# A change to a kernel

A Trainium2 kernel in raw Bass. Each change is traced through the code before it is run; then its result is given, and at the end why.

## The inputs

From the reference program:

~~~python
kernel_name = 'mk_xattn_ffn_d1_seqx_r8_b5b2c8'
~~~

The reference program's inputs, by name, type and shape:

~~~text
x: float32 [8, 128, 512]
ctx_4096: float32 [8, 128, 512]
pos_BxS2: int32 [8, 128]
mask_BxSxS2_ik0: int32 [8, 128, 128]
L0_xattn_Wq: float32 [512, 4096]
L0_xattn_Wk: float32 [512, 1024]
L0_xattn_Wv: float32 [512, 1024]
L0_xattn_Wo: float32 [4096, 512]
L0_ffn_router_weight: float32 [64, 512]
L0_ffn_router_bias: float32 [64]
L0_ffn_expert_bias: float32 [64, 512]
~~~

## The kernel

This version passes the check below. Parts that the changes do not touch are left out, as marked.

~~~python
from contextlib import ExitStack
import numpy as np
import concourse.bass as bass
from concourse import mybir
F32 = mybir.dt.float32
F32R = mybir.dt.float32r
BF16 = mybir.dt.bfloat16
I32 = mybir.dt.int32
ALU = mybir.AluOpType
ACT = mybir.ActivationFunctionType
X_AXIS = mybir.AxisListType.X
B, S, E = 8, 128, 512
KV, GH, D = 8, 4, 128
NX, TOP = 64, 8
MAX_POS, THETA = 512, 10000.0
EPS = 1e-5
SCALE = float(D) ** -0.5
MASKED = -(2.0**100)
P = 128
W = 512
C = E // P
T = B * S
HALF = D // 2
HB = W // S
NH = T // W
KB = KV // GH
STEPS = KV * B
QT = KV * NH * GH
AHEAD = 7
FIRST = 2
U_K = 0
U_V = U_K + KV * NH
U_Q = U_V + KB * B
X_AFTER = 5
KEYS = [(0, 0), (1, 0), (0, 1), (1, 1)] + [(g, half) for g in range(2, KV) for half in range(NH)]
RA, RB = 2, 4
A_Q = KV
B_O = KB * C
FF = 4
WK = 4
def xattn_ffn(nc, x, ctx, pos, mask, rope, wq, wk, wv, wo, router, router_bias, expert_bias, out):
    with ExitStack() as stack:
        kib = 1024
        base = -(-nc.sbuf_base // 32) * 32
        def at(name, cols, dt, offset, parts=P):
            return nc.alloc_sbuf_tensor_at(name, [parts] + cols, dt, offset=base + int(offset * kib))
        def bank(name):
            return stack.enter_context(nc.psum_tensor(name, [P, W], F32))
        def sem(name):
            return stack.enter_context(nc.semaphore(name))
        xT_hi = at("xT_hi", [C, T], F32R, 0)
        xT_lo = at("xT_lo", [C, T], F32R, 16)
        resid = at("resid", [B, E], F32, 32)
        cosT = at("cosT", [T], F32, 48)
        sinT = at("sinT", [T], F32, 52)
        mask_bias = at("mask_bias", [B, S], BF16, 56)
        kT = at("kT", [KV, T], F32, 58)
        values = at("values", [B, KV * D], F32, 90)
        table = at("table", [B, 2 * D], F32, 90)
        mask_in = at("mask_in", [B, S], I32, 98)
        ctx_in = at("ctx_in", [C, T], F32, 74)
        ff_x = at("ff_x", [FF, E], F32, 58)
        ff_xT = at("ff_xT", [E], F32, 66)
# ... lines 64 to 68 left out
        ff_keptT = at("ff_keptT", [S], F32, 73, NX)
        wv_hi = [at("wv0_hi", [C, W], F32R, 122), at("wv1_hi", [C, W], F32R, 138)]
        wv_lo = [at("wv0_lo", [C, W], F32R, 130), at("wv1_lo", [C, W], F32R, 146)]
        wq_hi = at("wq_hi", [GH, C, D], F32R, 122)
        wq_lo = at("wq_lo", [GH, C, D], F32R, 130)
        wk_hi = at("wk_hi", [WK, C, D], F32R, 138)
        wk_lo = at("wk_lo", [WK, C, D], F32R, 146)
        qT = at("qT", [2, GH, W], F32, 138)
        ctxT_hi = at("ctxT_hi", [C, T], F32R, 154)
        ctxT_lo = at("ctxT_lo", [C, T], F32R, 170)
        wo_hi = at("wo_hi", [GH, E], F32R, 154)
# ... lines 80 to 87 left out
        ring_a = at("ring_a", [RA, W], F32, 186)
        ring_b = at("ring_b", [RB, W], F32, 190)
        rot = at("rot", [2, W], F32, 198)
        x_norm = at("x_norm", [2, E], F32, 198)
        ident = at("ident", [P], F32, 202)
        routerT = at("routerT", [C, NX], F32, 202.5)
        ebias = at("ebias", [E], F32, 203.5, NX)
        ones = at("ones", [P], F32, 206.75, 1)
        rbias = at("rbias", [NX], F32, 205.5, 1)
# ... lines 97 to 100 left out
        x_stats = at("x_stats", [B, 6], F32, 206)
        x_mv = at("x_mv", [B, 2], F32, 206.1875)
        x_var = at("x_var", [B], F32, 206.25)
        x_rstd = at("x_rstd", [B], F32, 206.28125)
        power = at("power", [B], F32, 206.3125)
# ... lines 106 to 119 left out
        proj = [bank("proj0"), bank("proj1")]
        score = [bank("score0"), bank("score1")]
        probT = bank("probT")
        attnT = bank("attnT")
        outp = [bank("outp0"), bank("outp1")]
        key_banks = proj + outp
        table_bank = [score[0], score[1], probT, attnT]
        mixes = [[(proj[1], slice(0, E))]] * (B - 2) + [[(score[1], slice(0, E))],
                                                        [(score[0], slice(0, E // 2)), (probT, slice(E // 2, E))]]
        x_bank = [probT, attnT]
# ... lines 130 to 136 left out
        dma_router = sem("dma_router")
        dma_ffn = sem("dma_ffn")
        dma_out = [sem("dma_out0"), sem("dma_out1")]
        ident_done = sem("ident_done")
        ones_done = sem("ones_done")
        power_done = sem("power_done")
        pos_wrapped = sem("pos_wrapped")
        pos_summed = sem("pos_summed")
        pos_done = sem("pos_done")
        x_counted = sem("x_counted")
        x_averaged = sem("x_averaged")
        var_done = sem("var_done")
        rstd_done = sem("rstd_done")
        norm_done = sem("norm_done")
        mask_done = sem("mask_done")
        table_ps = sem("table_ps")
        table_done = sem("table_done")
        proj_done = sem("proj_done")
        ctx_hi = sem("ctx_hi")
        ctx_lo = sem("ctx_lo")
        x_ps = sem("x_ps")
        x_hi = sem("x_hi")
        x_lo = sem("x_lo")
        proj_free = sem("proj_free")
        rot_done = sem("rot_done")
        sin_done = sem("sin_done")
        rope_done = sem("rope_done")
        a_hi = sem("a_hi")
        a_lo = sem("a_lo")
        b_hi = sem("b_hi")
        b_lo = sem("b_lo")
# ... lines 168 to 203 left out
        f_added = sem("f_added")
        f_out = sem("f_out")
        def projection_bank(u):
            return key_banks[u % len(key_banks)] if u < U_V else proj[u % 2]
        block = stack.enter_context(nc.Block())
        def wait_ring(eng, sems, r, ring):
            r0, g, per = r if isinstance(r, tuple) else (r, 0, 0)
            eng.wait_ge(sems[r0 % ring], 16 * (r0 // ring + 1) + g * (16 * per // ring))
        def heads(tile):
            return tile.rearrange("p (h k) -> p h k", h=GH)
        def chunks(tile):
            return tile.rearrange("p (c k) -> p c k", c=C)
        @block.sync
        def _(sp):
            def load_wo(g, h):
                sp.wait_ge(b_lo, B_O - RB + h + 1 + g * GH)
                sp.dma_start(ring_b[:, h, :], wo[bass.ds(g * (GH * D) + h * D, D), :]).then_inc(dma_b[h % RB], 16)
            def load_wq(g, h):
                sp.wait_ge(a_lo, A_Q - RA + h + 1 + g * GH)
                sp.dma_start(ring_a[:, h % RA, :], wq[bass.ds(g * (GH * P) + h * P, P), :]).then_inc(dma_a[h % RA], 16)
            def load_wv(i):
                half, c = i // C, i % C
                sp.dma_start(ring_b[:, i % RB, :], wv[c * P:(c + 1) * P, half * W:(half + 1) * W]).then_inc(dma_b[i % RB], 16)
            for half in range(NH):
                sp.dma_start(ring_a[:, half, :], wk[half]).then_inc(dma_a[half], 16)
                for c in range(C):
                    cols = slice(half * W, (half + 1) * W)
                    sp.dma_start(ctx_in[:, c, cols], ctx[c * P:(c + 1) * P, cols]).then_inc(dma_ctx[half * C + c], 16)
            for r in range(RA, KV):
                sp.wait_ge(a_lo, r - RA + 1)
                sp.dma_start(ring_a[:, r % RA, :], wk[r]).then_inc(dma_a[r % RA], 16)
                if r == RA + 1:
                    sp.wait_ge(dma_table[B - 1], 16)
                    for half in range(NH):
                        rows = slice(half * HB, (half + 1) * HB)
                        sp.dma_start(resid[:, rows, :], x[rows].rearrange("b s e -> s b e")).then_inc(dma_x[half], 16)
                if r == RA + 2:
                    sp.dma_start(mask_in[:, :, :], mask).then_inc(dma_mask, 16)
                    sp.dma_start(routerT[:, :, :], router).then_inc(dma_router, 16)
                    sp.dma_start(ebias[:, :], expert_bias).then_inc(dma_ffn, 16)
                    sp.dma_start(rbias[:, :], router_bias.unsqueeze(0)).then_inc(dma_ffn, 16)
                if r == RA + 3:
                    for i in range(RB):
                        load_wv(i)
            for i in range(RB, KB * C):
                sp.wait_ge(b_lo, i - RB + 1)
                load_wv(i)
            load_wq(0, 0)
            load_wq(0, 1)
            for h in range(GH):
                load_wo(0, h)
            load_wq(0, 2)
            load_wq(0, 3)
            load_wq(1, 0)
            load_wq(1, 1)
            def stream(g):
                for h in range(GH):
                    load_wo(g + 1, h)
                load_wq(g + 1, 2)
                load_wq(g + 1, 3)
# ... lines 264 to 268 left out
            for b in range(B):
                for i, (_, cols) in enumerate(mixes[b]):
                    sp.wait_ge(f_out, b + i + 1)
                    sp.dma_start(out[b, :, cols], ff_out[:, b % 2, cols]).then_inc(dma_out[b % 2], 16)
            for i, stored in enumerate(dma_out):
                sp.wait_ge(stored, 16 * sum(len(mixes[b]) for b in range(i, B, 2)))
        @block.gpsimd
        def _(pool):
            def rotate(k, half):
                k0, g, per = k
                pool.wait_ge(rot_done, k0 + 1 + g * per)
                pool.tensor_tensor(rot[:, k0 % 2, :], rot[:, k0 % 2, :], sinT[:, half * W:(half + 1) * W],
                                   ALU.mult).then_inc(sin_done, 1)
            def lo_a(dst, hi, slot, count):
                pool.wait_ge(a_hi, count)
                pool.tensor_tensor(dst, chunks(ring_a[:, slot, :]), hi.bitcast(F32), ALU.subtract).then_inc(a_lo, 1)
            def lo_b(dst, hi, slot, count):
                pool.wait_ge(b_hi, count)
                pool.tensor_tensor(dst, ring_b[:, slot, :], hi.bitcast(F32), ALU.subtract).then_inc(b_lo, 1)
            pool.memset(ident[:, :], 0.0).then_inc(ident_done, 1)
            pool.memset(power[:, :], -0.5).then_inc(power_done, 1)
            pool.memset(ones[:, :], 1.0).then_inc(ones_done, 1)
            pool.wait_ge(ident_done, 1)
            pool.affine_select(out=ident[:, :], in_=ident[:, :], compare_op=ALU.not_equal, fill=1.0, base=0,
                               pattern=[[-1, P]], channel_multiplier=1).then_inc(ident_done, 1)
            pool.wait_ge(pos_done, 1)
            for b in range(B):
                pool.indirect_dma_start(table[:, b, :], None, rope,
                                        bass.IndirectOffsetOnAxis(ap=pos_idx[:, b:b + 1], axis=0),
                                        bounds_check=MAX_POS - 1).then_inc(dma_table[b], 16)
            for k, (g, half) in enumerate(KEYS):
                if g == 0:
                    pool.wait_ge(table_done, 2 * (half + 1))
                rotate((k, 0, 0), half)
                if k % NH == NH - 1:
                    i = k // NH
                    if i + 2 < KV:
                        lo_a(wk_lo[:, (i + 2) % WK], wk_hi[:, (i + 2) % WK], i % RA, i + 3)
                    if 3 <= i < 3 + C:
                        lo_b(wv_lo[0][:, i - 3, :], wv_hi[0][:, i - 3, :], (i - 3) % RB, i - 2)
            pool.wait_ge(power_done, 1)
            pool.wait_ge(var_done, 1)
            pool.tensor_tensor(x_rstd[:, :], x_var[:, :], power[:, :], ALU.pow).then_inc(rstd_done, 1)
            for i in range(C, 2 * C):
                lo_b(wv_lo[1][:, i - C, :], wv_hi[1][:, i - C, :], i % RB, i + 1)
            for h in range(GH):
                lo_a(wq_lo[:, h], wq_hi[:, h], h % RA, A_Q + h + 1)
            def soften(p, count):
                pool.wait_ge(rsum_done, count)
                pool.tensor_tensor(probs[:, p], probs[:, p], rsum[:, p, :].unsqueeze(2).broadcast_to([P, GH, S]),
                                   ALU.mult).then_inc(soft_done, 1)
            def lo_v(g, b, first):
                n = b + g * B
                pool.wait_ge(vhi_done, n + 1)
                if not (first and b < 2):
                    pool.wait_ge(pv_done, n - 1)
                pool.tensor_tensor(v_lo[:, b % 2, :], values[:, b, bass.ds(g * D, D)], v_hi[:, b % 2, :].bitcast(F32),
                                   ALU.subtract).then_inc(vlo_done, 1)
            for j in range(AHEAD):
                rotate((KV * NH + j, 0, 0), j // GH % NH)
# ... lines 329 to 351 left out
            def ffn(b):
                if b >= 3:
                    ffn_add(b - 3)
                if 1 <= b < B + 1:
                    ffn_rstd(b - 1)
            def ffn_rstd(b):
                pool.wait_ge(f_var, b + 1)
                if b >= 1:
                    pool.wait_ge(f_x, b)
                pool.tensor_tensor(ff_rstd[:, :], ff_var[:, :], power[:, 0:1], ALU.pow).then_inc(f_rstd, 1)
            def ffn_add(b):
                pool.wait_ge(f_scaled, b + 1)
                pool.tensor_tensor(resid[:, b, :], ff_x[:, b % FF, :], resid[:, b, :], ALU.add).then_inc(f_added, 1)
# ... lines 365 to 374 left out
        def _(act):
            def swap_halves(u, k):
                u0, k0, g, per = u[0], k, u[1], u[2]
                bank = projection_bank(u0)
                act.wait_ge(proj_done, u0 + 1 + g * per)
                if k0 >= 2:
                    act.wait_ge(rope_done, k0 - 1 + g * per)
                act.activation(rot[0:HALF, k0 % 2, :], bank[HALF:P, :], ACT.Copy)
                act.activation(rot[HALF:P, k0 % 2, :], bank[0:HALF, :], ACT.Copy).then_inc(rot_done, 1)
            def hi_a(dst, slot):
                act.activation(dst, chunks(ring_a[:, slot, :]), ACT.Copy).then_inc(a_hi, 1)
            def hi_b(dst, slot):
                act.activation(dst, ring_b[:, slot, :], ACT.Copy).then_inc(b_hi, 1)
            def hi_x(b):
                act.wait_ge(x_ps, b + 1)
                act.activation(xT_hi[:, :, b * S:(b + 1) * S], chunks(x_bank[b % 2][:, :]), ACT.Copy).then_inc(x_hi, 1)
            act.dma_start(pos_in[:, :], pos).then_inc(dma_pos, 16)
            act.wait_ge(power_done, 1)
            act.activation(warm[:, :], power[:, 0:1], ACT.Exp)
            def copy_table(half):
                for kind, dst in enumerate((cosT, sinT)):
                    i = 2 * half + kind
                    act.wait_ge(table_ps, i + 1)
                    act.activation(dst[:, half * W:(half + 1) * W], table_bank[i][:, :], ACT.Copy).then_inc(table_done, 1)
            for half in range(NH):
                wait_ring(act, dma_a, half, RA)
                hi_a(wk_hi[:, half], half)
                for c in range(C):
                    cols = slice(half * W, (half + 1) * W)
                    act.wait_ge(dma_ctx[half * C + c], 16)
                    act.activation(ctxT_hi[:, c, cols], ctx_in[:, c, cols], ACT.Copy).then_inc(ctx_hi, 1)
            for k in range(KV * NH):
                swap_halves((U_K + k, 0, 0), k)
                if 1 <= k <= NH:
                    copy_table(k - 1)
                if k % NH == NH - 1:
                    i = k // NH
                    if i + 2 < KV:
                        wait_ring(act, dma_a, i + 2, RA)
                        hi_a(wk_hi[:, (i + 2) % WK], i % RA)
                    if 3 <= i < 3 + C:
                        wait_ring(act, dma_b, i - 3, RB)
                        hi_b(wv_hi[0][:, i - 3, :], (i - 3) % RB)
            for i in range(C, 2 * C):
                wait_ring(act, dma_b, i, RB)
                hi_b(wv_hi[1][:, i - C, :], i % RB)
            for b in range(B - GH):
                hi_x(b)
            act.wait_ge(proj_done, U_V + B)
            for h in range(GH):
                wait_ring(act, dma_a, A_Q + h, RA)
                hi_a(wq_hi[:, h], h % RA)
                hi_x(B - GH + h)
            def exps(p, count, first=False):
                act.wait_ge(max_done, count)
                if not first:
                    act.wait_ge(pt_done, count - FIRST)
                for h in range(GH):
                    last = act.activation(probs[:, p, h, :], heads(score[p][:, :])[:, h, :], ACT.Exp,
                                          bias=negmax[:, p, h:h + 1], accum_out=sums[:, p, h:h + 1])
                last.then_inc(exp_done, 1)
            def hi_v(g, b, first):
                if not (first and b < 2):
                    act.wait_ge(pv_done, b + g * B - 1)
                act.activation(v_hi[:, b % 2, :], values[:, b, bass.ds(g * D, D)], ACT.Copy).then_inc(vhi_done, 1)
            def hi_p(n, first):
                act.wait_ge(pt_done, n + 1)
                if not first:
                    act.wait_ge(pv_done, n)
                act.activation(pT_hi[:, :], probT[:, :], ACT.Copy).then_inc(pt_hi, 1)
            def hi_wo(g, h):
                wait_ring(act, dma_b, (B_O + h, g, GH), RB)
                hi_b(wo_hi[:, h, :], h)
# ... lines 448 to 496 left out
            def ffn_xT(b):
                act.wait_ge(f_xT, b + 1)
                if b >= 1:
                    act.wait_ge(f_logit, b)
                act.activation(ff_xT[:, :], proj[0][:, :], ACT.Copy).then_inc(f_xTs, 1)
            def ffn_scale(b):
                act.wait_ge(f_wsum, b + 1)
                act.activation(ff_x[:, b % FF, :], ff_x[:, b % FF, :], ACT.Copy,
                               scale=ff_wsum[:, b % 2:b % 2 + 1]).then_inc(f_scaled, 1)
            def ffn_exp(b):
                act.wait_ge(f_max, b + 1)
                if b >= 1:
                    act.wait_ge(f_prob, b)
                act.activation(ff_exp[:, :], proj[0][:, 0:NX], ACT.Exp, bias=ff_negmax[:, :],
                               accum_out=ff_sum[:, :]).then_inc(f_exp, 1)
            def ffn_kept(b):
                act.wait_ge(f_keptT, b + 1)
                if b >= 1:
                    act.wait_ge(f_mix, b)
                act.activation(ff_keptT[:, :], mixes[b][0][0][0:NX, 0:S], ACT.Copy).then_inc(f_keptTs, 1)
# ... lines 517 to 532 left out
        def _(dve):
            def times_cos(u, k, g, per, dst, half):
                dve.wait_ge(rot_done, k + 1 + g * per)
                dve.tensor_tensor(dst, projection_bank(u)[:, :], cosT[:, half * W:(half + 1) * W],
                                  ALU.mult).then_inc(proj_free, 1)
            def add_rotated(u, k, g, per, dst):
                dve.wait_ge(sin_done, k + 1 + g * per)
                dve.wait_ge(proj_free, u + 1 + g * per)
                dve.tensor_tensor(dst, dst, rot[:, k % 2, :], ALU.add).then_inc(rope_done, 1)
            dve.wait_ge(dma_pos, 16)
            dve.tensor_scalar(pos_wrap[:, :], pos_in[:, :], 0.0, float(MAX_POS), ALU.is_lt, ALU.mult).then_inc(pos_wrapped, 1)
            dve.wait_ge(pos_wrapped, 1)
            dve.tensor_tensor(pos_sum[:, :], pos_in[:, :], pos_wrap[:, :], ALU.add).then_inc(pos_summed, 1)
            dve.wait_ge(pos_summed, 1)
            dve.tensor_scalar(pos_idx[:, :], pos_sum[:, :], 0.0, float(MAX_POS - 1), ALU.max, ALU.min).then_inc(pos_done, 1)
            for half in range(NH):
                dve.wait_ge(a_hi, half + 1)
                dve.tensor_tensor(wk_lo[:, half], chunks(ring_a[:, half, :]), wk_hi[:, half].bitcast(F32), ALU.subtract).then_inc(a_lo, 1)
                for c in range(C):
                    cols = slice(half * W, (half + 1) * W)
                    dve.wait_ge(ctx_hi, half * C + c + 1)
                    dve.tensor_tensor(ctxT_lo[:, c, cols], ctx_in[:, c, cols], ctxT_hi[:, c, cols].bitcast(F32),
                                      ALU.subtract).then_inc(ctx_lo, 1)
            for k, (g, half) in enumerate(KEYS):
                dst = kT[:, g, half * W:(half + 1) * W]
                if g == 0:
                    dve.wait_ge(table_done, 2 * (half + 1))
                times_cos(U_K + k, k, 0, 0, dst, half)
                add_rotated(U_K + k, k, 0, 0, dst)
                if k % NH == NH - 1:
                    b = k // NH
                    if b % HB == 0:
                        dve.wait_ge(dma_x[b // HB], 16)
                    dve.bn_stats(x_stats[:, b, :], resid[:, b, :]).then_inc(x_counted, 1)
                if k == KV:
                    dve.wait_ge(dma_mask, 16)
                    dve.tensor_scalar(mask_bias[:, :, :], mask_in[:, :, :], 0.0, MASKED, ALU.is_equal, ALU.mult).then_inc(mask_done, 1)
            def copy_values(i):
                half, b = i // B, i % B
                dve.wait_ge(proj_done, U_V + i + 1)
                dve.tensor_copy(values[:, b, half * W:(half + 1) * W], proj[i % 2][:, :]).then_inc(proj_free, 1)
            def normalise_x(b):
                if b >= 2:
                    dve.wait_ge(x_ps, b - 1)
                dve.tensor_scalar(x_norm[:, b % 2, :], resid[:, b, :], x_mv[:, b, 0:1], x_rstd[:, b:b + 1],
                                  ALU.subtract, ALU.mult).then_inc(norm_done, 1)
            def lo_x(b):
                rows = slice(b * S, (b + 1) * S)
                dve.wait_ge(x_hi, b + 1)
                dve.tensor_tensor(xT_lo[:, :, rows], chunks(x_bank[b % 2][:, :]), xT_hi[:, :, rows].bitcast(F32),
                                  ALU.subtract).then_inc(x_lo, 1)
            for i in range(KB * B):
                copy_values(i)
                if i == 0:
                    dve.wait_ge(x_counted, B)
                    for b in range(B):
                        dve.bn_aggr(x_mv[:, b, :], x_stats[:, b, :]).then_inc(x_averaged, 1)
                    dve.wait_ge(x_averaged, B)
                    dve.tensor_scalar(x_var[:, :], x_mv[:, :, 1], EPS, None, ALU.add).then_inc(var_done, 1)
                if i == X_AFTER - 2:
                    dve.wait_ge(rope_done, KV * NH)
                    dve.wait_ge(rstd_done, 1)
                if 0 <= i - X_AFTER + 2 < B:
                    normalise_x(i - X_AFTER + 2)
                if 0 <= i - X_AFTER - 1 < B:
                    lo_x(i - X_AFTER - 1)
            def rope_query(b0, g, part):
                j = b0
                half = j // GH
                dst = qT[:, half % 2, j % GH, :]
                if part == 0:
                    times_cos(U_Q + j, KV * NH + j, g, B, dst, half % NH)
                else:
                    add_rotated(U_Q + j, KV * NH + j, g, B, dst)
            def mask_scores(p, b, count):
                dve.wait_ge(qk_done, count)
                dve.scalar_tensor_tensor(heads(score[p][:, :]), heads(score[p][:, :]), SCALE,
                                         mask_bias[:, b, :].unsqueeze(1).broadcast_to([P, GH, S]),
                                         ALU.mult, ALU.add).then_inc(masked, 1)
            def row_max(p, count, first=False):
                dve.wait_ge(masked, count)
                if not first:
                    dve.wait_ge(exp_done, count - 2)
                dve.tensor_reduce(negmax[:, p, :], heads(score[p][:, :]), X_AXIS, ALU.max, negate=True).then_inc(max_done, 1)
            def invert_sums(p, count, first=False):
                dve.wait_ge(exp_done, count)
                if not first:
                    dve.wait_ge(soft_done, count - 2)
                dve.reciprocal(rsum[:, p, :], sums[:, p, :]).then_inc(rsum_done, 1)
# ... lines 622 to 630 left out
            def accumulate(b, count, first):
                dve.wait_ge(o_done, count * GH)
                if not first:
                    dve.wait_ge(acc_done, count - B)
                dve.tensor_tensor(resid[:, b, :], resid[:, b, :], outp[b % 2][:, :], ALU.add).then_inc(acc_done, 1)
            def lo_p(n, first=False):
                dve.wait_ge(pt_hi, n + 1)
                if not first:
                    dve.wait_ge(pv_done, n)
                dve.tensor_tensor(pT_lo[:, :], probT[:, :], pT_hi[:, :].bitcast(F32), ALU.subtract).then_inc(pt_lo, 1)
            def lo_o(n, first=False):
                dve.wait_ge(ot_hi, n + 1)
                if not first:
                    dve.wait_ge(o_done, n * GH)
                dve.tensor_tensor(oT_lo[:, :], attnT[:, :], oT_hi[:, :].bitcast(F32), ALU.subtract).then_inc(ot_lo, 1)
# ... lines 646 to 702 left out
            def ffn_norm(b):
                dve.wait_ge(f_rstd, b + 1)
                if b >= FF:
                    dve.wait_ge(f_xT, b - FF + 1)
                    dve.wait_ge(f_added, b - FF + 1)
                dve.tensor_scalar(ff_x[:, b % FF, :], resid[:, b, :], ff_mv[:, 0:1], ff_rstd[:, :],
                                  ALU.subtract, ALU.mult).then_inc(f_x, 1)
            def ffn_max(b):
                dve.wait_ge(f_logit, b + 1)
                if b >= 1:
                    dve.wait_ge(f_exp, b)
                dve.tensor_reduce(ff_negmax[:, :], proj[0][:, 0:NX], X_AXIS, ALU.max, negate=True).then_inc(f_max, 1)
# ... lines 715 to 756 left out
        def _(pe):
            def pair(ps, operands, start, stop):
                s_hi, s_lo, m_hi, m_lo = operands
                pe.matmul(ps, s_hi, m_hi, start=start, stop=False)
                pe.matmul(ps, s_hi, m_lo, start=False, stop=False)
                return pe.matmul(ps, s_lo, m_hi, start=False, stop=stop)
            def three(ps, pairs):
                for i, operands in enumerate(pairs):
                    last = pair(ps, operands, i == 0, i == len(pairs) - 1)
                return last
            def transpose_table(half):
                for b in range(half * HB, (half + 1) * HB):
                    pe.wait_ge(dma_table[b], 16)
                for kind in range(2):
                    i = 2 * half + kind
                    for b in range(HB):
                        last = pe.transpose(table_bank[i][:, b * S:(b + 1) * S], table[:, half * HB + b, kind * D:(kind + 1) * D],
                                            ident[:, :])
                    last.then_inc(table_ps, 1)
            for k, (g, half) in enumerate(KEYS):
                u = U_K + k
                if g < 2 or half == 0:
                    pe.wait_ge(a_lo, g + 1)
                if k >= len(key_banks):
                    pe.wait_ge(proj_free, u - len(key_banks) + 1)
                cols = slice(half * W, (half + 1) * W)
                for c in range(C):
                    if g == 0:
                        pe.wait_ge(ctx_lo, half * C + c + 1)
                    last = pair(projection_bank(u)[:, :], (wk_hi[:, g % WK, c, :], wk_lo[:, g % WK, c, :],
                                                           ctxT_hi[:, c, cols], ctxT_lo[:, c, cols]), c == 0, c == C - 1)
                last.then_inc(proj_done, 1)
                if k == 1:
                    pe.wait_ge(ident_done, 2)
                if 1 <= k <= NH:
                    transpose_table(k - 1)
            for i in range(KB * B):
                half, b = i // B, i % B
                if b == 0:
                    pe.wait_ge(b_lo, (half + 1) * C)
                u = U_V + i
                pe.wait_ge(proj_free, u - 1 if i >= 2 else u - len(key_banks) + 1)
                rows = slice(b * S, (b + 1) * S)
                three(proj[u % 2][:, :], [(ctxT_hi[:, c, rows], ctxT_lo[:, c, rows],
                                           wv_hi[half][:, c, :], wv_lo[half][:, c, :]) for c in range(C)]).then_inc(proj_done, 1)
                t = i - X_AFTER
                if 0 <= t < B:
                    pe.wait_ge(norm_done, t + 1)
                    if t == 0:
                        pe.wait_ge(table_done, 2 * NH)
                    if t >= 2:
                        pe.wait_ge(x_lo, t - 1)
                    for c in range(C):
                        last = pe.transpose(x_bank[t % 2][:, c * P:(c + 1) * P], x_norm[:, t % 2, c * P:(c + 1) * P], ident[:, :])
                    last.then_inc(x_ps, 1)
            def project_query(b0, g):
                h, half = b0 % GH, b0 // GH % NH
                if half == 0:
                    pe.wait_ge(a_lo, A_Q + b0 // B * GH + h + 1 + g * GH)
                pe.wait_ge(proj_free, U_Q + b0 - 1 + g * B)
                cols = slice(half * W, (half + 1) * W)
                three(proj[b0 % 2][:, :], [(wq_hi[:, h, c, :], wq_lo[:, h, c, :],
                                            xT_hi[:, c, cols], xT_lo[:, c, cols]) for c in range(C)]).then_inc(proj_done, 1)
            def scores(b0, g, first=False):
                p, b = b0 % 2, b0 % B
                half = b0 // HB
                pe.wait_ge(rope_done, KV * NH + (half + 1) * GH + g * B)
                if not first:
                    pe.wait_ge(exp_done, b0 - 1 + g * B)
# ... lines 826 to 903 left out
            def ffn_mix(b):
                pe.wait_ge(f_keptTs, b + 1)
                for bank, cols in mixes[b]:
                    pe.matmul(bank[:, cols], ff_keptT[:, :], ebias[:, cols], start=True, stop=True).then_inc(f_mix, 1)
# ... lines 908 to 930 left out
def rope_table():
    inv = (np.float32(1.0) / np.float32(THETA) ** (np.arange(0, D, 2, dtype=np.float32) / np.float32(D))).astype(np.float32)
    angle = np.arange(MAX_POS, dtype=np.float32)[:, None] * inv[None, :]
    cos, sin = np.cos(angle), np.sin(angle)
    return np.concatenate([cos, cos, -sin, sin], axis=1).astype(np.float32)
def kernel(x, ctx_4096, pos_BxS2, mask_BxSxS2_ik0, L0_xattn_Wq, L0_xattn_Wk, L0_xattn_Wv, L0_xattn_Wo,
# ... lines 937 to 939 left out
    def tiled(w, n):
        return w.reshape(C, P, n, D).transpose(2, 1, 0, 3).reshape(n, P, C * D)
# ... lines 942 to 948 left out
        "wk": tiled(np.asarray(L0_xattn_Wk), KV),
# ... lines 950 to 957 left out
    ins = [nc.dram_tensor(k, a.shape, mybir.dt.from_np(a.dtype), kind="ExternalInput").ap() for k, a in arrays.items()]
    out = nc.dram_tensor("out", (B, S, E), F32, kind="ExternalOutput").ap()
# ... lines 960 to 962 left out
~~~

## The check

Each version is built for the chip and then run in the instruction-level simulator with its race detector on. The run must end, and the outputs must be finite and agree with the reference within bounds. A version can fail by a data race, a semaphore race, a deadlock, NaN or inf, wrong values, a read of memory that it has not written, or a refusal by the build. The simulator fills memory that was never written with NaN and refuses most reads of bytes that still belong to an earlier tile.

## Change 1, to the kernel above

~~~diff
--- before.py
+++ after.py
@@ -28,11 +28,13 @@
 QT = KV * NH * GH
 AHEAD = 7
 FIRST = 2
-U_K = 0
-U_V = U_K + KV * NH
-U_Q = U_V + KB * B
-X_AFTER = 5
-KEYS = [(0, 0), (1, 0), (0, 1), (1, 1)] + [(g, half) for g in range(2, KV) for half in range(NH)]
+U_V = 0
+U_K = U_V + KB * B
+U_Q = U_K + KV * NH
+TABLE_AFTER = 5, 7
+X_AFTER = 10
+WARM = 10
+KEYS = [(g, half) for g in range(KV) for half in range(NH)]
 RA, RB = 2, 4
 A_Q = KV
 B_O = KB * C
@@ -56,8 +58,8 @@
         mask_bias = at("mask_bias", [B, S], BF16, 56)
         kT = at("kT", [KV, T], F32, 58)
         values = at("values", [B, KV * D], F32, 90)
-        table = at("table", [B, 2 * D], F32, 90)
-        mask_in = at("mask_in", [B, S], I32, 98)
+        table = at("table", [B, 2 * D], F32, 58)
+        mask_in = at("mask_in", [B, S], I32, 66)
         ctx_in = at("ctx_in", [C, T], F32, 74)
         ff_x = at("ff_x", [FF, E], F32, 58)
         ff_xT = at("ff_xT", [E], F32, 66)
@@ -69,11 +71,11 @@
         ff_keptT = at("ff_keptT", [S], F32, 73, NX)
         wv_hi = [at("wv0_hi", [C, W], F32R, 122), at("wv1_hi", [C, W], F32R, 138)]
         wv_lo = [at("wv0_lo", [C, W], F32R, 130), at("wv1_lo", [C, W], F32R, 146)]
-        wq_hi = at("wq_hi", [GH, C, D], F32R, 122)
-        wq_lo = at("wq_lo", [GH, C, D], F32R, 130)
-        wk_hi = at("wk_hi", [WK, C, D], F32R, 138)
-        wk_lo = at("wk_lo", [WK, C, D], F32R, 146)
-        qT = at("qT", [2, GH, W], F32, 138)
+        wk_hi = at("wk_hi", [WK, C, D], F32R, 122)
+        wk_lo = at("wk_lo", [WK, C, D], F32R, 130)
+        qT = at("qT", [2, GH, W], F32, 122)
+        wq_hi = at("wq_hi", [GH, C, D], F32R, 138)
+        wq_lo = at("wq_lo", [GH, C, D], F32R, 146)
         ctxT_hi = at("ctxT_hi", [C, T], F32R, 154)
         ctxT_lo = at("ctxT_lo", [C, T], F32R, 170)
         wo_hi = at("wo_hi", [GH, E], F32R, 154)
@@ -88,7 +90,7 @@
         ring_a = at("ring_a", [RA, W], F32, 186)
         ring_b = at("ring_b", [RB, W], F32, 190)
         rot = at("rot", [2, W], F32, 198)
-        x_norm = at("x_norm", [2, E], F32, 198)
+        x_norm = at("x_norm", [2, E], F32, 190)
         ident = at("ident", [P], F32, 202)
         routerT = at("routerT", [C, NX], F32, 202.5)
         ebias = at("ebias", [E], F32, 203.5, NX)
@@ -122,7 +124,7 @@
         probT = bank("probT")
         attnT = bank("attnT")
         outp = [bank("outp0"), bank("outp1")]
-        key_banks = proj + outp
+        early_banks = proj + outp
         table_bank = [score[0], score[1], probT, attnT]
         mixes = [[(proj[1], slice(0, E))]] * (B - 2) + [[(score[1], slice(0, E))],
                                                         [(score[0], slice(0, E // 2)), (probT, slice(E // 2, E))]]
@@ -137,6 +139,7 @@
         dma_router = sem("dma_router")
         dma_ffn = sem("dma_ffn")
         dma_out = [sem("dma_out0"), sem("dma_out1")]
+        warm_done = sem("warm_done")
         ident_done = sem("ident_done")
         ones_done = sem("ones_done")
         power_done = sem("power_done")
@@ -204,7 +207,7 @@
         f_added = sem("f_added")
         f_out = sem("f_out")
         def projection_bank(u):
-            return key_banks[u % len(key_banks)] if u < U_V else proj[u % 2]
+            return early_banks[u % len(early_banks)] if u < U_Q else proj[u % 2]
         block = stack.enter_context(nc.Block())
         def wait_ring(eng, sems, r, ring):
             r0, g, per = r if isinstance(r, tuple) else (r, 0, 0)
@@ -224,32 +227,34 @@
             def load_wv(i):
                 half, c = i // C, i % C
                 sp.dma_start(ring_b[:, i % RB, :], wv[c * P:(c + 1) * P, half * W:(half + 1) * W]).then_inc(dma_b[i % RB], 16)
-            for half in range(NH):
-                sp.dma_start(ring_a[:, half, :], wk[half]).then_inc(dma_a[half], 16)
-                for c in range(C):
-                    cols = slice(half * W, (half + 1) * W)
-                    sp.dma_start(ctx_in[:, c, cols], ctx[c * P:(c + 1) * P, cols]).then_inc(dma_ctx[half * C + c], 16)
+            def load_ctx(half, c):
+                cols = slice(half * W, (half + 1) * W)
+                sp.dma_start(ctx_in[:, c, cols], ctx[c * P:(c + 1) * P, cols]).then_inc(dma_ctx[half * C + c], 16)
+            def load_x(half):
+                rows = slice(half * HB, (half + 1) * HB)
+                sp.dma_start(resid[:, rows, :], x[rows].rearrange("b s e -> s b e")).then_inc(dma_x[half], 16)
+            for c in range(C):
+                load_ctx(0, c)
+                load_wv(c)
+            for c in range(C):
+                load_ctx(1, c)
+            load_x(0)
+            for i in range(RB, KB * C):
+                sp.wait_ge(b_lo, i - RB + 1)
+                load_wv(i)
+            load_x(1)
+            for r in range(RA):
+                sp.dma_start(ring_a[:, r, :], wk[r]).then_inc(dma_a[r], 16)
+            sp.dma_start(mask_in[:, :, :], mask).then_inc(dma_mask, 16)
+            sp.dma_start(routerT[:, :, :], router).then_inc(dma_router, 16)
+            sp.dma_start(ebias[:, :], expert_bias).then_inc(dma_ffn, 16)
+            sp.dma_start(rbias[:, :], router_bias.unsqueeze(0)).then_inc(dma_ffn, 16)
             for r in range(RA, KV):
                 sp.wait_ge(a_lo, r - RA + 1)
                 sp.dma_start(ring_a[:, r % RA, :], wk[r]).then_inc(dma_a[r % RA], 16)
-                if r == RA + 1:
-                    sp.wait_ge(dma_table[B - 1], 16)
-                    for half in range(NH):
-                        rows = slice(half * HB, (half + 1) * HB)
-                        sp.dma_start(resid[:, rows, :], x[rows].rearrange("b s e -> s b e")).then_inc(dma_x[half], 16)
-                if r == RA + 2:
-                    sp.dma_start(mask_in[:, :, :], mask).then_inc(dma_mask, 16)
-                    sp.dma_start(routerT[:, :, :], router).then_inc(dma_router, 16)
-                    sp.dma_start(ebias[:, :], expert_bias).then_inc(dma_ffn, 16)
-                    sp.dma_start(rbias[:, :], router_bias.unsqueeze(0)).then_inc(dma_ffn, 16)
-                if r == RA + 3:
-                    for i in range(RB):
-                        load_wv(i)
-            for i in range(RB, KB * C):
-                sp.wait_ge(b_lo, i - RB + 1)
-                load_wv(i)
             load_wq(0, 0)
             load_wq(0, 1)
+            sp.wait_ge(x_ps, B)
             for h in range(GH):
                 load_wo(0, h)
             load_wq(0, 2)
@@ -296,23 +301,24 @@
                 pool.indirect_dma_start(table[:, b, :], None, rope,
                                         bass.IndirectOffsetOnAxis(ap=pos_idx[:, b:b + 1], axis=0),
                                         bounds_check=MAX_POS - 1).then_inc(dma_table[b], 16)
+            pool.wait_ge(b_lo, C)
+            for i in range(C, 2 * C):
+                lo_b(wv_lo[1][:, i - C, :], wv_hi[1][:, i - C, :], i % RB, i + 1)
+            pool.wait_ge(power_done, 1)
+            pool.wait_ge(var_done, 1)
+            pool.tensor_tensor(x_rstd[:, :], x_var[:, :], power[:, :], ALU.pow).then_inc(rstd_done, 1)
+            for r in range(WK):
+                lo_a(wk_lo[:, r], wk_hi[:, r], r % RA, r + 1)
             for k, (g, half) in enumerate(KEYS):
                 if g == 0:
                     pool.wait_ge(table_done, 2 * (half + 1))
                 rotate((k, 0, 0), half)
-                if k % NH == NH - 1:
-                    i = k // NH
-                    if i + 2 < KV:
-                        lo_a(wk_lo[:, (i + 2) % WK], wk_hi[:, (i + 2) % WK], i % RA, i + 3)
-                    if 3 <= i < 3 + C:
-                        lo_b(wv_lo[0][:, i - 3, :], wv_hi[0][:, i - 3, :], (i - 3) % RB, i - 2)
-            pool.wait_ge(power_done, 1)
-            pool.wait_ge(var_done, 1)
-            pool.tensor_tensor(x_rstd[:, :], x_var[:, :], power[:, :], ALU.pow).then_inc(rstd_done, 1)
-            for i in range(C, 2 * C):
-                lo_b(wv_lo[1][:, i - C, :], wv_hi[1][:, i - C, :], i % RB, i + 1)
-            for h in range(GH):
-                lo_a(wq_lo[:, h], wq_hi[:, h], h % RA, A_Q + h + 1)
+                if half == NH - 1 and g + WK < KV:
+                    r = g + WK
+                    lo_a(wk_lo[:, r % WK], wk_hi[:, r % WK], r % RA, r + 1)
+                elif half == NH - 1:
+                    h = g + WK - KV
+                    lo_a(wq_lo[:, h], wq_hi[:, h], h % RA, A_Q + h + 1)
             def soften(p, count):
                 pool.wait_ge(rsum_done, count)
                 pool.tensor_tensor(probs[:, p], probs[:, p], rsum[:, p, :].unsqueeze(2).broadcast_to([P, GH, S]),
@@ -396,35 +402,42 @@
                     i = 2 * half + kind
                     act.wait_ge(table_ps, i + 1)
                     act.activation(dst[:, half * W:(half + 1) * W], table_bank[i][:, :], ACT.Copy).then_inc(table_done, 1)
+            def hi_ctx(half, c):
+                cols = slice(half * W, (half + 1) * W)
+                act.wait_ge(dma_ctx[half * C + c], 16)
+                act.activation(ctxT_hi[:, c, cols], ctx_in[:, c, cols], ACT.Copy).then_inc(ctx_hi, 1)
+            def hi_wv(i):
+                wait_ring(act, dma_b, i, RB)
+                hi_b(wv_hi[i // C][:, i % C, :], i % RB)
+            def hi_wk(r):
+                wait_ring(act, dma_a, r, RA)
+                hi_a(wk_hi[:, r % WK], r % RA)
+            for c in range(C):
+                hi_ctx(0, c)
+                hi_wv(c)
+            for c in range(C):
+                hi_ctx(1, c)
+            for i in range(C, 2 * C):
+                hi_wv(i)
             for half in range(NH):
-                wait_ring(act, dma_a, half, RA)
-                hi_a(wk_hi[:, half], half)
-                for c in range(C):
-                    cols = slice(half * W, (half + 1) * W)
-                    act.wait_ge(dma_ctx[half * C + c], 16)
-                    act.activation(ctxT_hi[:, c, cols], ctx_in[:, c, cols], ACT.Copy).then_inc(ctx_hi, 1)
-            for k in range(KV * NH):
+                copy_table(half)
+            act.wait_ge(proj_done, U_V + B)
+            for r in range(RA):
+                hi_wk(r)
+            for b in range(U_K - X_AFTER):
+                hi_x(b)
+                if b < RA:
+                    hi_wk(RA + b)
+            for k, (g, half) in enumerate(KEYS):
                 swap_halves((U_K + k, 0, 0), k)
-                if 1 <= k <= NH:
-                    copy_table(k - 1)
-                if k % NH == NH - 1:
-                    i = k // NH
-                    if i + 2 < KV:
-                        wait_ring(act, dma_a, i + 2, RA)
-                        hi_a(wk_hi[:, (i + 2) % WK], i % RA)
-                    if 3 <= i < 3 + C:
-                        wait_ring(act, dma_b, i - 3, RB)
-                        hi_b(wv_hi[0][:, i - 3, :], (i - 3) % RB)
-            for i in range(C, 2 * C):
-                wait_ring(act, dma_b, i, RB)
-                hi_b(wv_hi[1][:, i - C, :], i % RB)
-            for b in range(B - GH):
-                hi_x(b)
-            act.wait_ge(proj_done, U_V + B)
-            for h in range(GH):
-                wait_ring(act, dma_a, A_Q + h, RA)
-                hi_a(wq_hi[:, h], h % RA)
-                hi_x(B - GH + h)
+                if U_K + k - X_AFTER < B:
+                    hi_x(U_K + k - X_AFTER)
+                if half == NH - 1 and g + WK < KV:
+                    hi_wk(g + WK)
+                elif half == NH - 1:
+                    h = g + WK - KV
+                    wait_ring(act, dma_a, A_Q + h, RA)
+                    hi_a(wq_hi[:, h], h % RA)
             def exps(p, count, first=False):
                 act.wait_ge(max_done, count)
                 if not first:
@@ -539,38 +552,29 @@
                 dve.wait_ge(sin_done, k + 1 + g * per)
                 dve.wait_ge(proj_free, u + 1 + g * per)
                 dve.tensor_tensor(dst, dst, rot[:, k % 2, :], ALU.add).then_inc(rope_done, 1)
+            dve.memset(rot[:, 0, :], 0.0).then_inc(warm_done, 1)
             dve.wait_ge(dma_pos, 16)
             dve.tensor_scalar(pos_wrap[:, :], pos_in[:, :], 0.0, float(MAX_POS), ALU.is_lt, ALU.mult).then_inc(pos_wrapped, 1)
             dve.wait_ge(pos_wrapped, 1)
             dve.tensor_tensor(pos_sum[:, :], pos_in[:, :], pos_wrap[:, :], ALU.add).then_inc(pos_summed, 1)
             dve.wait_ge(pos_summed, 1)
             dve.tensor_scalar(pos_idx[:, :], pos_sum[:, :], 0.0, float(MAX_POS - 1), ALU.max, ALU.min).then_inc(pos_done, 1)
-            for half in range(NH):
-                dve.wait_ge(a_hi, half + 1)
-                dve.tensor_tensor(wk_lo[:, half], chunks(ring_a[:, half, :]), wk_hi[:, half].bitcast(F32), ALU.subtract).then_inc(a_lo, 1)
-                for c in range(C):
-                    cols = slice(half * W, (half + 1) * W)
-                    dve.wait_ge(ctx_hi, half * C + c + 1)
-                    dve.tensor_tensor(ctxT_lo[:, c, cols], ctx_in[:, c, cols], ctxT_hi[:, c, cols].bitcast(F32),
-                                      ALU.subtract).then_inc(ctx_lo, 1)
-            for k, (g, half) in enumerate(KEYS):
-                dst = kT[:, g, half * W:(half + 1) * W]
-                if g == 0:
-                    dve.wait_ge(table_done, 2 * (half + 1))
-                times_cos(U_K + k, k, 0, 0, dst, half)
-                add_rotated(U_K + k, k, 0, 0, dst)
-                if k % NH == NH - 1:
-                    b = k // NH
-                    if b % HB == 0:
-                        dve.wait_ge(dma_x[b // HB], 16)
-                    dve.bn_stats(x_stats[:, b, :], resid[:, b, :]).then_inc(x_counted, 1)
-                if k == KV:
-                    dve.wait_ge(dma_mask, 16)
-                    dve.tensor_scalar(mask_bias[:, :, :], mask_in[:, :, :], 0.0, MASKED, ALU.is_equal, ALU.mult).then_inc(mask_done, 1)
+            def lo_ctx(half, c):
+                cols = slice(half * W, (half + 1) * W)
+                dve.wait_ge(ctx_hi, half * C + c + 1)
+                dve.tensor_tensor(ctxT_lo[:, c, cols], ctx_in[:, c, cols], ctxT_hi[:, c, cols].bitcast(F32),
+                                  ALU.subtract).then_inc(ctx_lo, 1)
+            for c in range(C):
+                lo_ctx(0, c)
+                dve.wait_ge(b_hi, c + 1)
+                dve.tensor_tensor(wv_lo[0][:, c, :], ring_b[:, c, :], wv_hi[0][:, c, :].bitcast(F32),
+                                  ALU.subtract).then_inc(b_lo, 1)
+            for c in range(C):
+                lo_ctx(1, c)
             def copy_values(i):
                 half, b = i // B, i % B
                 dve.wait_ge(proj_done, U_V + i + 1)
-                dve.tensor_copy(values[:, b, half * W:(half + 1) * W], proj[i % 2][:, :]).then_inc(proj_free, 1)
+                dve.tensor_copy(values[:, b, half * W:(half + 1) * W], projection_bank(U_V + i)[:, :]).then_inc(proj_free, 1)
             def normalise_x(b):
                 if b >= 2:
                     dve.wait_ge(x_ps, b - 1)
@@ -581,21 +585,39 @@
                 dve.wait_ge(x_hi, b + 1)
                 dve.tensor_tensor(xT_lo[:, :, rows], chunks(x_bank[b % 2][:, :]), xT_hi[:, :, rows].bitcast(F32),
                                   ALU.subtract).then_inc(x_lo, 1)
+            def x_stage(u):
+                if 0 <= u - X_AFTER + 2 < B:
+                    normalise_x(u - X_AFTER + 2)
+                if 0 <= u - X_AFTER - 1 < B:
+                    lo_x(u - X_AFTER - 1)
             for i in range(KB * B):
                 copy_values(i)
-                if i == 0:
+                if i in (4, 7):
+                    half = 0 if i == 4 else 1
+                    dve.wait_ge(dma_x[half], 16)
+                    for b in range(half * HB, (half + 1) * HB):
+                        dve.bn_stats(x_stats[:, b, :], resid[:, b, :]).then_inc(x_counted, 1)
+                if i == 7:
                     dve.wait_ge(x_counted, B)
                     for b in range(B):
                         dve.bn_aggr(x_mv[:, b, :], x_stats[:, b, :]).then_inc(x_averaged, 1)
                     dve.wait_ge(x_averaged, B)
                     dve.tensor_scalar(x_var[:, :], x_mv[:, :, 1], EPS, None, ALU.add).then_inc(var_done, 1)
                 if i == X_AFTER - 2:
-                    dve.wait_ge(rope_done, KV * NH)
                     dve.wait_ge(rstd_done, 1)
-                if 0 <= i - X_AFTER + 2 < B:
-                    normalise_x(i - X_AFTER + 2)
-                if 0 <= i - X_AFTER - 1 < B:
-                    lo_x(i - X_AFTER - 1)
+                    dve.wait_ge(b_lo, KB * C)
+                x_stage(U_V + i)
+                if i == KB * B - 3:
+                    dve.wait_ge(dma_mask, 16)
+                    dve.tensor_scalar(mask_bias[:, :, :], mask_in[:, :, :], 0.0, MASKED, ALU.is_equal, ALU.mult).then_inc(mask_done, 1)
+            dve.wait_ge(mask_done, 1)
+            for k, (g, half) in enumerate(KEYS):
+                dst = kT[:, g, half * W:(half + 1) * W]
+                if g == 0:
+                    dve.wait_ge(table_done, 2 * (half + 1))
+                times_cos(U_K + k, k, 0, 0, dst, half)
+                add_rotated(U_K + k, k, 0, 0, dst)
+                x_stage(U_K + k)
             def rope_query(b0, g, part):
                 j = b0
                 half = j // GH
@@ -773,42 +795,62 @@
                         last = pe.transpose(table_bank[i][:, b * S:(b + 1) * S], table[:, half * HB + b, kind * D:(kind + 1) * D],
                                             ident[:, :])
                     last.then_inc(table_ps, 1)
+            pe.wait_ge(warm_done, 1)
+            for i in range(WARM):
+                pe.matmul(attnT[:, 0:P], rot[:, 0, 0:P], rot[:, 0, 0:P], start=True, stop=True)
+            early = range(len(early_banks))
+            for c in range(C):
+                pe.wait_ge(ctx_hi, c + 1)
+                pe.wait_ge(b_hi, c + 1)
+                for b in early:
+                    pe.matmul(projection_bank(U_V + b)[:, :], ctxT_hi[:, c, b * S:(b + 1) * S], wv_hi[0][:, c, :],
+                              start=c == 0, stop=False)
+                pe.wait_ge(ctx_lo, c + 1)
+                for b in early:
+                    pe.matmul(projection_bank(U_V + b)[:, :], ctxT_lo[:, c, b * S:(b + 1) * S], wv_hi[0][:, c, :],
+                              start=False, stop=False)
+                pe.wait_ge(b_lo, c + 1)
+                for b in early:
+                    last = pe.matmul(projection_bank(U_V + b)[:, :], ctxT_hi[:, c, b * S:(b + 1) * S], wv_lo[0][:, c, :],
+                                     start=False, stop=c == C - 1)
+                    if c == C - 1:
+                        last.then_inc(proj_done, 1)
+            def transpose_x(b):
+                pe.wait_ge(norm_done, b + 1)
+                if b == 0:
+                    pe.wait_ge(table_done, 2 * NH)
+                if b >= 2:
+                    pe.wait_ge(x_lo, b - 1)
+                for c in range(C):
+                    last = pe.transpose(x_bank[b % 2][:, c * P:(c + 1) * P], x_norm[:, b % 2, c * P:(c + 1) * P], ident[:, :])
+                last.then_inc(x_ps, 1)
+            for i in range(len(early_banks), KB * B):
+                half, b = i // B, i % B
+                u = U_V + i
+                if b == 0:
+                    pe.wait_ge(b_lo, (half + 1) * C)
+                if i == HB:
+                    pe.wait_ge(ctx_lo, 2 * C)
+                pe.wait_ge(proj_free, u - len(early_banks) + 1)
+                rows = slice(b * S, (b + 1) * S)
+                three(projection_bank(u)[:, :], [(ctxT_hi[:, c, rows], ctxT_lo[:, c, rows],
+                                                  wv_hi[half][:, c, :], wv_lo[half][:, c, :]) for c in range(C)]).then_inc(proj_done, 1)
+                if i == TABLE_AFTER[0]:
+                    pe.wait_ge(ident_done, 2)
+                if i in TABLE_AFTER:
+                    transpose_table(TABLE_AFTER.index(i))
+                if 0 <= u - X_AFTER < B:
+                    transpose_x(u - X_AFTER)
             for k, (g, half) in enumerate(KEYS):
                 u = U_K + k
-                if g < 2 or half == 0:
+                if half == 0:
                     pe.wait_ge(a_lo, g + 1)
-                if k >= len(key_banks):
-                    pe.wait_ge(proj_free, u - len(key_banks) + 1)
+                pe.wait_ge(proj_free, u - len(early_banks) + 1)
                 cols = slice(half * W, (half + 1) * W)
-                for c in range(C):
-                    if g == 0:
-                        pe.wait_ge(ctx_lo, half * C + c + 1)
-                    last = pair(projection_bank(u)[:, :], (wk_hi[:, g % WK, c, :], wk_lo[:, g % WK, c, :],
-                                                           ctxT_hi[:, c, cols], ctxT_lo[:, c, cols]), c == 0, c == C - 1)
-                last.then_inc(proj_done, 1)
-                if k == 1:
-                    pe.wait_ge(ident_done, 2)
-                if 1 <= k <= NH:
-                    transpose_table(k - 1)
-            for i in range(KB * B):
-                half, b = i // B, i % B
-                if b == 0:
-                    pe.wait_ge(b_lo, (half + 1) * C)
-                u = U_V + i
-                pe.wait_ge(proj_free, u - 1 if i >= 2 else u - len(key_banks) + 1)
-                rows = slice(b * S, (b + 1) * S)
-                three(proj[u % 2][:, :], [(ctxT_hi[:, c, rows], ctxT_lo[:, c, rows],
-                                           wv_hi[half][:, c, :], wv_lo[half][:, c, :]) for c in range(C)]).then_inc(proj_done, 1)
-                t = i - X_AFTER
-                if 0 <= t < B:
-                    pe.wait_ge(norm_done, t + 1)
-                    if t == 0:
-                        pe.wait_ge(table_done, 2 * NH)
-                    if t >= 2:
-                        pe.wait_ge(x_lo, t - 1)
-                    for c in range(C):
-                        last = pe.transpose(x_bank[t % 2][:, c * P:(c + 1) * P], x_norm[:, t % 2, c * P:(c + 1) * P], ident[:, :])
-                    last.then_inc(x_ps, 1)
+                three(projection_bank(u)[:, :], [(wk_hi[:, g % WK, c, :], wk_lo[:, g % WK, c, :],
+                                                  ctxT_hi[:, c, cols], ctxT_lo[:, c, cols]) for c in range(C)]).then_inc(proj_done, 1)
+                if 0 <= u - X_AFTER < B:
+                    transpose_x(u - X_AFTER)
             def project_query(b0, g):
                 h, half = b0 % GH, b0 // GH % NH
                 if half == 0:
~~~

### Trace

**Step 1. Hunks in order.**
- Constants: U_V=0, U_K=16, U_Q=32 (unchanged). TABLE_AFTER=(5,7), X_AFTER=10, WARM=10, and KEYS becomes g-major.
- SBUF: table moves to 58 and mask_in to 66, both under kT. wk and qT move to 122, wq to 138, and x_norm to 190, over ring_b slots 0 and 1.
- Banks: `key_banks` becomes `early_banks`, and every unit below 32 uses proj0, proj1, outp0, outp1 by u%4. A new semaphore warm_done appears.
- SP: ctx, wv and x load first, then wk. The `dma_table` wait is removed and an `x_ps` wait added.
- Pool: wv1 lo parts, then rstd, then wk lo parts. All a_lo increments now come from Pool.
- ACT: new order of hi parts, table copies and hi_x.
- DVE: rot memset, wv0 lo parts, values, statistics, then keys. `x_stage` runs through both phases.
- PE: warm-up matmuls, four interleaved groups, remaining V, then keys, with transposes moved.

**Step 2. Warm-up.** `dve.memset(rot[:, 0, :], 0.0)` increments warm_done before PE reads rot, so no unwritten byte is read. ACT's first overwrite, `swap_halves` at k=0, waits proj_done 17, and the Trainium skill's tensor engine page says matmuls complete in program order. attnT is next written by the table transposes on the same PE, so that bank has one writer until ACT waits table_ps.

**Step 3. Early groups.** For c=0..3 PE waits ctx_hi, b_hi, ctx_lo and b_lo, each c+1. Four accumulations are open at once. Does one start clear another? The Trainium skill's PSUM page confines the clearing to one bank; units 0..3 use four different banks. Each has `start=c == 0` only on its first product and stops on the last lo product of c=3. proj_done reaches 1..4 in unit order. ctx columns are b*128 up to 511, all half 0. Unit 4 waits ctx_lo 8, and unit 8 waits b_lo 8.

**Step 4. b_lo has two incrementers.** DVE makes counts 1..4; Pool has `pool.wait_ge(b_lo, C)` before its four. No wait can therefore be met by a mixture. a_lo now has Pool alone, and proj_free has DVE alone.

**Step 5. ring_b and wv.** load_wv(4) waits b_lo 1, after the hi and lo reads of slot 0; load_wv(7) waits b_lo 4. ACT's `wait_ring` for i=4 wants 32 on dma_b[0]. Loads, hi and lo run 0..7 without a gap.

**Step 6. x_norm over ring_b.** Could normalise_x(0) meet a live wv slice? At i=8 DVE executes `dve.wait_ge(b_lo, KB * C)`, so all eight loads and reads are over. On the other side, SP has `sp.wait_ge(x_ps, B)` before load_wo(0,0), and x_ps 8 follows the last transpose. Both edges are covered. rot no longer shares bytes with x_norm, so the removed rope_done wait is not needed for that.

**Step 7. wk over wv0, wq over wv1, qT over wk.** ACT waits proj_done 8 before hi_wk(0), and Pool's lo_a follows a_hi: wv0 is finished. hi_wk(4) follows k=1's swap, which waited proj_done 18, so slot 0's two users (units 16, 17) are done. Pool's lo_a(4) follows rotate k=1, hence the same fact. The last, hi_wk(7), follows unit 23. wq h=0 comes at g=4, k=9, after proj_done 26, with wv1 long finished. The first qT write waits rot_done 17, which needs query unit 32 complete, so PE has left wk.

**Step 8. kT over table, mask_in, ctx_in.** kT head 0 half 0 is 58..60 KiB, table batches 0 and 1; `table_done` 2 means both half-0 transposes are complete. k=1 waits 4; k=2 and 3 write 62..66, batches 4..7, after that. Head 2 covers mask_in; `dve.wait_ge(mask_done, 1)` precedes all keys. Heads 4..7 cover ctx_in, whose ACT reads ended before ctx_hi 8, which DVE waited. values at 90..122 no longer has a tenant.

**Step 9. Table and x banks.** Transposes after unit 5 write score0 and score1, after unit 7 probT and attnT. PE waits dma_table and ident_done first. ACT copies all four. transpose_x(0) waits table_done 4. transpose_x(b), b>=2, waits x_lo b-1; lo_x waits x_hi, so PE, ACT and DVE take turns per bank.

**Step 10. Does the x pipeline lock?** DVE step u runs normalise_x(u-8), waiting x_ps u-9, and lo_x(u-11). PE step u runs transpose_x(u-10), needing norm u-9 (DVE step u-2) and x_lo u-11 (lo_x(u-12), step u-1).
- u=10: norm 1 came at step 8; normalise_x(2) waits x_ps 1.
- u=13: transpose_x(3) needs x_lo 2, from lo_x(1) at step 12.
- u=17: transpose_x(7) needs x_lo 6, from lo_x(5) after key 0. That needs x_hi 6, made before ACT enters the keys. Key 0 itself needs unit 16 only.
- u=18: lo_x(7) needs x_hi 8, made at ACT k=1.

Every edge points backward.

**Step 11. Other queues.** DVE i=7 needs dma_x[1]; SP sends it after b_lo 4. Pool waits var_done from that same i=7, then releases rstd. ACT does hi_wk 0 and 1, then hi_x(0), then hi_wk(2), whose load needs a_lo 1. Pool's lo_a(0) needs a_hi 1, already given. load_wq(0,0) wants a_lo 7 and load_wq(0,1) a_lo 8, reached at Pool g=3. ACT first needs wq at g=4. load_wq(0,2) wants a_lo 9 after x_ps 8, and is used at g=6. There is no cycle.

**Step 12. Units to queries.** PE unit u waits proj_free u-3, the previous user of its bank; u=16 waits 13. DVE's times_cos waits rot_done, so a freed bank has no ACT reader. Query 32 waits proj_free 31 and uses proj0, last held by 28. Query 33 waits 32, so outp1 is empty before later writes. xT for the queries: proj_free 31 is key 14, after lo_x(7) at key 2. wo_hi over ctxT: ACT's k=15 swap waits proj_done 32, so any later ACT write finds ctxT unused. Pool's rotate k=15 and DVE's key 15 inherit that.

**Step 13. Removed dma_table wait.** resid at 32..48 overlaps no printed buffer. Were the pos buffers under resid, x_stats or routerT, the earlier loads and bn_stats would lack an order. Their offsets are among the left-out lines. Printed offsets leave 205.75..206 free, room for four 32-byte rows, so nothing printed supports a clash.

**Step 14. Weighing.** No fault is found. The riskiest new access is x_norm in ring_b, closed by `dve.wait_ge(b_lo, KB * C)` and `sp.wait_ge(x_ps, B)`. The residue is the unprinted placements. The forecast is that the version should pass.

Verdict before the run: it passes the check (chance of passing: 85 in 100).

### Result

The version passed the check. It also gave the right result on a Trainium2 chip.

## Why change 1 passed

A near version failed with a data race:

~~~text
RaceCondition: Single-core race (core 0)
WRITE(rot_90) without proper synchronization with prior op READ(x_norm_91) which is PE instruction #255, but this WRITE is only synchronized with PE instructions through #254.
Prior Instruction I-3001 :  PE Matmult wait:S[x_lo]>=5 out=[dt.float32@probT_set:[[512, 128], [1, 128]]] in=[dt.float32@ident_92_set:[[128, 128], [1, 128]], dt.float32@x_norm_91_set:[[1024, 128], [1, 128]]] start_tensor_calc=True stop_tensor_calc=True is_transpose=True tile_size=(128, 128) tile_position=(0, 0) 
[cut]
~~~

From that version to this one:

~~~diff
--- before.py
+++ after.py
@@ -91,5 +91,5 @@
         ring_b = at("ring_b", [RB, W], F32, 190)
         rot = at("rot", [2, W], F32, 198)
-        x_norm = at("x_norm", [2, E], F32, 198)
+        x_norm = at("x_norm", [2, E], F32, 190)
         ident = at("ident", [P], F32, 202)
         routerT = at("routerT", [C, NX], F32, 202.5)
@@ -255,4 +255,5 @@
             load_wq(0, 0)
             load_wq(0, 1)
+            sp.wait_ge(x_ps, B)
             for h in range(GH):
                 load_wo(0, h)
@@ -605,4 +606,5 @@
                 if i == X_AFTER - 2:
                     dve.wait_ge(rstd_done, 1)
+                    dve.wait_ge(b_lo, KB * C)
                 x_stage(U_V + i)
                 if i == KB * B - 3:
~~~

The easiest place to break was the storage of `x_norm`. Two transposes now run inside the key loop: `transpose_x(6)` and `transpose_x(7)`, after units 16 and 17. The near version kept `x_norm` at 198, on the bytes of `rot`.

Its message shows a PE transpose of `x_norm` into probT waiting `x_lo` >= 5, which is `transpose_x(6)`. The write to `rot` was ordered only through PE instruction #254, one short of the read. The writer is not printed. It is likely ACT's `swap_halves` for k=0, which waits `proj_done` 17. Unit 16 raises that count before PE issues the transpose, so nothing stops ACT from overwriting slot 0.

The passing version puts `x_norm` at 190, over slots 0 and 1 of `ring_b`. `dve.wait_ge(b_lo, KB * C)` holds the first normalise until all eight wv slices are consumed, and `sp.wait_ge(x_ps, B)` holds the first wo load until the eighth transpose is done.

The rule comes from code and message: a semaphore raised by a compute instruction covers that instruction and that engine's earlier compute, not what it issues later. What `x_norm` at 190 would do without either new wait was not run.

The trace in hindsight. The forecast was right. Step 6 decided it: it names both waits around `ring_b` and notes that "rot no longer shares bytes with x_norm", the very overlap that failed in the near version. It did not spell out the race that overlap gives at unit 16. Step 10's counts recompute: `transpose_x(7)` waits `x_lo` 6, and `lo_x(5)` supplies it after key 0. Step 13 rested on left-out offsets, and step 12 partly on the unprinted later ACT writes to `wo_hi`. The pass settles both doubts for the simulator, and the chip run gave the right result.

To carry over. When a staging buffer shares bytes with another and the work that reads it moves into a later loop, check that the other tenant's writer waits on a count raised by or after the last read. A count raised by an earlier matmul on the same engine does not cover it.
